# A change to a kernel

A Trainium2 kernel in raw Bass. Each change is traced through the code before it is run; then its result is given, and at the end why.

## The inputs

From the reference program:

~~~python
kernel_name = 'mk_adj_resnorm_d2_adj_r2_f394a6'
~~~

The reference program's inputs, by name, type and shape:

~~~text
x: float32 [8, 1024, 256]
adj: int32 [8, 1024, 1024]
L0_gnn_W: float32 [256, 256]
L0_gnn_b: float32 [256]
L0_gnn_attn: float32 [256, 256]
L1_gnn_attn_w: float32 [3, 512]
L1_gnn_attn_b: float32 [3]
L1_gnn_W1: float32 [3, 256, 1024]
L1_gnn_b1: float32 [3, 1024]
L1_gnn_W2: float32 [3, 1024, 256]
L1_gnn_b2: float32 [3, 256]
L1_gnn_g1: float32 [3, 256]
L1_gnn_beta1: float32 [3, 256]
L1_gnn_g2: float32 [3, 256]
L1_gnn_beta2: float32 [3, 256]
~~~

## The kernel

This version passes the check below. Parts that the changes do not touch are left out, as marked.

~~~python
from contextlib import ExitStack
import concourse.bass as bass
from concourse import mybir
P = 128
F32 = mybir.dt.float32
F32R = mybir.dt.float32r
BF16 = mybir.dt.bfloat16
I32 = mybir.dt.int32
ALU = mybir.AluOpType
ACT = mybir.ActivationFunctionType
KILO = 1024
MASKED = -1.0e30
# ... lines 13 to 15 left out
BANK = 512
# ... lines 17 to 20 left out
VS = 3
EARLY = 6
def shapes(x, w1):
    B, N, D = x.shape
    F = w1.shape[2]
# ... lines 26 to 32 left out
    for sem, value in waits:
# ... lines 34 to 40 left out
class Memory:
    ALIGN = 32
    def __init__(self, nc, ctx, x, w1):
        B, N, D, _, NT, KD, _ = shapes(x, w1)
# ... lines 45 to 51 left out
        first = -(-nc.sbuf_base // self.ALIGN) * self.ALIGN
        ctx.enter_context(nc.sbuf_tensor("arena", [P, (total + self.ALIGN) // 4], F32))
# ... lines 54 to 58 left out
        self.ident = self.place("ident", [P, P])
        self.A = ctx.enter_context(nc.psum_tensor("A", [P, BANK // P, BANK], F32))
        self.PT = ctx.enter_context(nc.psum_tensor("PT", [P, N], F32))
        self.Y = ctx.enter_context(nc.psum_tensor("Y", [P, BANK // P, D], F32))
        self.G = [self.PT[:, i * BANK:(i + 1) * BANK] for i in range(2)]
# ... lines 64 to 80 left out
def first_stage(nc, ctx, mem, x, adj, W, bias, attn, aw0, x1_dram, mask_dram, w1, s_next_x):
    B, N, D, _, NT, KD, _ = shapes(x, w1)
# ... lines 83 to 85 left out
    TC = BANK // P
# ... lines 87 to 91 left out
    def sb(name, shape, dt=F32, on="always"):
        return mem.place("a_" + name, shape, dt, on)
    def sem(name):
        return ctx.enter_context(nc.semaphore("a_" + name))
    ident = mem.ident
# ... lines 97 to 103 left out
    mv = sb("mv", [P, 2, 2])
    ve = sb("ve", [P, 2])
    rstd = sb("rstd", [P, 2])
    half = sb("half", [P, 1])
    eps = sb("eps", [P, 1])
# ... lines 109 to 128 left out
    xo = sb("xo", [P, 2, D], F32, "rows at work")
    aw = sb("aw", [P, 2, D], F32, "rows at work")
    prod = sb("prod", [P, 2, D], F32, "rows at work")
    S = [mem.A[:, 2 * i:2 * i + 2, :].rearrange("p a n -> p (a n)") for i in range(2)]
    PT = mem.PT
    O, J = (mem.Y[:, 2 * i:2 * i + 2, :].rearrange("p a d -> p (a d)") for i in range(2))
    s_id = sem("ident")
    s_idr = sem("ident_copies")
    s_half = sem("half")
# ... lines 138 to 271 left out
    def scalar(act, beside):
# ... lines 273 to 277 left out
        def proj_hi(b, par, p):
            part, c, k = p // (NC * KD), p % (NC * KD) // KD, p % KD
            act.wait_ge(s_mm, PJ * b + p + 1)
            src = bank(b, p)[:, :]
# ... lines 282 to 337 left out
    def vector(dve, beside):
# ... lines 339 to 347 left out
        def proj_lo(b, par, p):
            part, c, k = p // (NC * KD), p % (NC * KD) // KD, p % KD
            dve.wait_ge(s_phi, PJ * b + p + 1)
            src = bank(b, p)[:, :]
# ... lines 352 to 480 left out
    def tensor(pe, beside, line_copied):
# ... lines 482 to 490 left out
        def project(b, par, p, start):
# ... lines 492 to 499 left out
            if part == 0:
                for q in range(TC):
                    mm = pe.transpose(out[:, q * P:(q + 1) * P], xs[:, TC * c + q, k * P:(k + 1) * P], ident[:, :])
            elif part in (1, 2):
                src, w = (xT, wT) if part == 1 else (hT[par], at)
                pe.wait_ge(s_plo, PJ * b + NC * KD * (part - 1) + KD * (c + 1))
                cs, os = slice(c * BANK, (c + 1) * BANK), slice(k * P, (k + 1) * P)
                for i in range(KD):
                    mm = split_product(pe, out[:, :], (w[0][:, i, os], w[1][:, i, os]),
                                       (src[0][:, i, cs], src[1][:, i, cs]), i == 0, i == KD - 1)
            else:
                g = p % (NC * KD)
                for q in range(2):
                    ts = slice((2 * g + q) * P, (2 * g + q + 1) * P)
                    for i in range(KD):
                        o = out[:, q * D + i * P:q * D + (i + 1) * P]
                        pe.matmul(o, hT[par][0][:, i, ts], ident_r[:, :], start=True, stop=False)
                        mm = pe.matmul(o, hT[par][1][:, i, ts], ident_r[:, :], start=False, stop=True)
            mm.then_inc(s_mm, 1)
        def scores(b, par, j, start):
# ... lines 520 to 524 left out
            ts = slice(j * P, (j + 1) * P)
            for c in range(NC):
                cs = slice(c * BANK, (c + 1) * BANK)
                for k in range(KD):
                    mm = split_product(pe, S[j % 2][:, cs], (haT[par][0][:, k, ts], haT[par][1][:, k, ts]),
                                       (hT[par][0][:, k, cs], hT[par][1][:, k, cs]), k == 0, k == KD - 1)
            mm.then_inc(s_s, 1)
        def transpose_probs(b, j, start):
# ... lines 533 to 535 left out
            for g in range(2):
                if not start:
                    pe.wait_ge(s_tlo, 2 * n - 1 + g)
                for q in range(TC):
                    js = slice((TC * g + q) * P, (TC * g + q + 1) * P)
                    mm = pe.transpose(PT[:, js], t[j % 2][:, js], ident[:, :])
                mm.then_inc(s_tr, 1)
        def values(b, par, k, start):
# ... lines 544 to 553 left out
            for j in range(NT):
# ... lines 555 to 557 left out
                mm = pe.matmul(out[:, 0:D], hi[:, js], hn[par][1][:, j, :], start=False, stop=(j == NT - 1))
# ... lines 559 to 586 left out
def layer_buffers(nc, ctx, mem, x, w1, s_rows):
    B, N, D, F, NT, KD, KF = shapes(x, w1)
    L = Layers()
    def sb(name, shape, dt=F32, on="always"):
        return mem.place(name, shape, dt, on)
    def sem(name):
        return ctx.enter_context(nc.semaphore(name))
    LAYERS = w1.shape[0]
    DE = D + 2
    TC = BANK // P
    L.ident = mem.ident
    L.uv = mem.uv
    L.x = mem.x_rows
    L.A, L.G, L.Y, L.lines = mem.A, mem.G, mem.Y, mem.PT
    L.half = sb("half", [P, TC])
    L.minus = sb("minus", [P, TC])
    L.eps = sb("eps", [P, TC])
    L.ab = sb("ab", [P, LAYERS])
    L.ub = sb("ub", [P, 2, NT])
    L.vcol = sb("vcol", [P, NT])
    L.v8 = sb("v8", [P, VS, NT])
    L.v2 = sb("v2", [P, VS, NT])
    L.top = sb("top", [P, 2, NT])
    L.z = sb("z", [P, NT])
    L.small = sb("small", [P, 2, NT])
    L.m = sb("m", [P, NT])
    L.rcol = sb("rcol", [P, 2, NT])
    L.line = sb("line", [2 * NT, P])
    L.spare = sb("spare", [P, N], BF16)
    L.mask = [sb("mask0", [P, N], BF16)]
    mem.again("spare")
    L.early = sb("early", [P, TC, D])
    L.vrow = [sb("vrow0", [P, N], F32, "raw weights")]
    L.vrow.append(sb("vrow1", [P, N], F32, "xs"))
    L.mask += [sb(f"mask{i}", [P, N], BF16, "xs") for i in (1, 2)]
    L.t = sb("t", [P, NT, BANK], F32, "xT")
    L.rrow = sb("rrow", [P, 2, 2, BANK], F32, "weights")
    later = "adjacency and odd values"
    L.x_hi = [sb("x_hi0", [P, NT, DE], F32R, "even batch"), sb("x_hi1", [P, NT, DE], F32R, later)]
    L.x_lo = [sb("x_lo0", [P, NT, D], F32R, "even batch"), sb("x_lo1", [P, NT, D], F32R, later)]
    L.maskT = sb("maskT", [P, NT, BANK], BF16, "even batch")
    L.w = [sb(f"w{f}", [P, 4, D], F32R, "even batch" if f < EARLY else later) for f in range(KF)]
    L.x1 = sb("x1", [P, TC, D], F32, later)
    L.aw = sb("aw", [P, 2, D], F32, later)
    L.b1 = sb("b1", [P, LAYERS, KF], F32, later)
    L.b1_less = sb("b1_less", [P, LAYERS, KF], F32, later)
    L.g1 = sb("g1", [P, LAYERS, KD], F32, later)
    L.be1 = sb("be1", [P, LAYERS, KD], F32, later)
    L.b2 = sb("b2", [P, LAYERS, KD], F32, later)
    L.b2_parts = sb("b2_parts", [P, LAYERS, KD, 2], F32R, later)
    L.shift = sb("shift", [P, LAYERS, KD], F32, later)
    L.rinv = sb("rinv", [P, TC], F32, later)
    L.st = sb("st", [P, TC, 6], F32, later)
    L.mv = sb("mv", [P, TC, 2], F32, later)
    L.ve = sb("ve", [P, TC], F32, later)
    L.rstd = sb("rstd", [P, TC], F32, later)
    L.nm = sb("nm", [P, TC], F32, later)
    L.nmr = sb("nmr", [P, TC], F32, later)
    L.st2 = sb("st2", [P, TC, 6], F32, later)
    L.mv2 = sb("mv2", [P, TC, 2], F32, later)
    L.ve2 = sb("ve2", [P, TC], F32, later)
# ... lines 648 to 653 stand in the diff
    L.h_hi = sb("h_hi", [P, KD, BANK], F32R, "rows at work")
    L.h_lo = sb("h_lo", [P, KD, BANK], F32R, "rows at work")
    L.g = sb("g", [P, 2, BANK], F32, "probabilities transposed")
    L.g_hi = sb("g_hi", [P, G_RING, BANK], F32R, "probabilities transposed")
    L.g_lo = sb("g_lo", [P, G_RING, BANK], F32R, "probabilities transposed")
    L.xo = [sb("xo0", [P, TC, D], F32, "probabilities"), sb("xo1", [P, TC, D], F32, "odd keys")]
    L.prod = sb("prod", [P, 2, D], F32, "probabilities")
    L.g2 = sb("g2", [P, D], F32, "probabilities")
    L.be2 = sb("be2", [P, D], F32, "probabilities")
    L.s_consts = sem("consts")
    L.s_ones = sem("ones")
    L.s_columns = sem("columns")
    L.s_ab_in = sem("ab_in")
    L.s_b2 = sem("b2_parts")
    L.s_fold = sem("b2_folded")
    L.s_b1 = sem("b1_less")
    L.s_g2_in = sem("g2_in")
    L.s_aw_in = sem("aw_in")
    L.s_raw_in = sem("raw_in")
    L.s_raw_hi = sem("raw_hi")
    L.s_raw_lo = sem("raw_lo")
    L.s_split_out = sem("split_out")
    L.s_split_in = sem("split_in")
    L.s_x_hi = sem("x_hi")
    L.s_x_lo = sem("x_lo")
    L.s_vprep = sem("vprep")
    L.s_vlineT = sem("vlineT")
    L.s_vline = sem("vline")
    L.s_vline_out = sem("vline_out")
    L.s_vrow_in = [sem(f"vrow_in{i}") for i in range(2)]
    L.s_top = sem("top")
    L.s_cols = sem("cols")
    L.s_rlineT = sem("rlineT")
    L.s_rline = sem("rline")
    L.s_rline_out = sem("rline_out")
    L.s_rrow_in = [sem(f"rrow_in{i}") for i in range(2)]
    L.s_t = sem("t")
    L.s_tm = [sem(f"tm{i}") for i in range(4)]
    L.s_exp = sem("exp")
    L.s_lo = sem("lo")
    L.s_agg = sem("agg")
    L.s_rinv = sem("rinv")
    L.s_u = sem("u")
    L.s_st = sem("st")
    L.s_mv = sem("mv")
    L.s_rs = sem("rs")
    L.s_n1 = sem("n1")
    L.s_hT = sem("hT")
    L.s_h = sem("h")
    L.s_h_lo = sem("h_lo")
    L.s_ffn1 = sem("ffn1")
    L.s_gelu = sem("gelu")
    L.s_g_lo = sem("g_lo")
    L.s_ffn2 = sem("ffn2")
    L.s_st2 = sem("st2")
    L.s_mv2 = sem("mv2")
    L.s_rs2 = sem("rs2")
    L.s_n2 = sem("n2")
# ... lines 712 to 719 stand in the diff
    L.s_x_in = s_rows
    L.s_mask = [sem(f"mask_in{i}") for i in range(MASKS)]
    L.s_maskT = [sem(f"maskT_in{i}") for i in range(2)]
    L.s_maskT_out = [sem(f"maskT_out{i}") for i in range(2)]
# ... lines 724 to 730 left out
def graph_layers(nc, L, stage, x, rows, out, mask, turned, split, vline, rline, par):
    attn_w, attn_b, W1, b1, W2, b2, g1, be1, g2, be2 = par
    B, N, D, F, NT, KD, KF = shapes(x, W1)
    LAYERS = W1.shape[0]
    DE, TC = D + 2, BANK // P
    NCH = N // BANK
    C = B * NCH
    K = LAYERS * C
    NB = LAYERS * B
    HALF = NT // 2
    COLS = 7 * NCH
# ... lines 742 to 747 left out
    FIRST = 2 * NT
# ... lines 749 to 755 left out
    def layer_of(k):
        return k // C
    def new_layer(k):
        return k % C == 0
# ... lines 760 to 763 left out
    def split_at(k):
        f = k % C - 4
        return [f] if layer_of(k) < LAYERS - 1 and 0 <= f < KF else []
# ... lines 767 to 770 left out
    def tops_of(k):
        first = TC * k + FIRST - 1
        return [r for r in range(max(first, FIRST), first + TC) if r < NT * NB]
    def sync(sp):
# ... lines 775 to 845 left out
        def load_raw(layer, f):
            n = KF * layer + f
            if n > 0:
                sp.wait_ge(L.s_split_out, 16 * n)
            raw_weights(layer, f, L.x1 if layer > 0 else L.early, L.s_raw_in)
# ... lines 851 to 853 left out
        def load_split(layer, f):
            if f == 0:
                sp.wait_ge(L.s_split_out, 16 * KF * (layer + 1))
            if layer > 0:
                sp.wait_ge(L.s_ffn2, KF * (C * layer - 1) + f + 1)
# ... lines 859 to 863 left out
        def load_norm2(layer):
            if layer == 0:
                sp.wait_ge(stage.s_tr, 2 * SLOTS)
            else:
                sp.wait_ge(L.s_scaled, 2 * C * layer)
            sp.dma_start(L.g2[:, :], g2[layer].partition_broadcast(P)).then_inc(L.s_g2_in, 16)
            sp.dma_start(L.be2[:, :], be2[layer].partition_broadcast(P)).then_inc(L.s_g2_in, 16)
        def load_attention(layer):
            if layer > 1:
                sp.wait_ge(L.s_uv, 2 * TC * C * (layer - 1))
# ... lines 874 to 889 stand in the diff
        def columns():
            sp.wait_ge(stage.s_pv, SLOTS)
            with nc.allow_non_contiguous_dma("columns of the layers' vectors"):
                for dst, src in ((L.b1, b1), (L.g1, g1), (L.be1, be1), (L.b2, b2)):
                    for layer in range(LAYERS):
                        sp.dma_start(dst[:, layer, :], src[layer].rearrange("(k p) -> p k", p=P)).then_inc(L.s_columns, 16)
# ... lines 896 to 934 left out
        def rest():
# ... lines 936 to 939 left out
            for f in range(EARLY, KF):
                load_split(0, f)
            sp.wait_ge(L.s_tm[3], 32)
            load_norm2(0)
# ... lines 944 to 950 stand in the diff
                if k == 0:
                    load_r(2)
# ... lines 953 to 964 stand in the diff
                if arriving:
                    for f in range(3):
                        load_split(arriving, f)
                if k >= 2 and layer_of(k - 2) < LAYERS - 1:
                    store(k - 2)
                if k + 2 < K:
# ... lines 971 to 975 left out
                for f in split_at(k):
                    store_split(layer_of(k) + 1, f)
                if arriving:
                    for f in range(3, KF - 3):
# ... lines 980 to 984 left out
                if arriving:
                    load_split(arriving, KF - 3)
# ... lines 987 to 1003 stand in the diff
            pool.memset(L.x_hi[i][:, :, D:D + 1].bitcast(F32), 1.0).then_inc(L.s_ones, 1)
            pool.memset(L.x_hi[i][:, :, D + 1:DE].bitcast(F32), 0.0).then_inc(L.s_ones, 1)
        def v_prepare(n):
            slot = NCH * n % C
            both = L.uv[:, slot:slot + NCH, :, :]
            if n >= B:
                pool.wait_ge(L.s_uv, 2 * TC * (NCH * n + NCH - C))
# ... lines 1011 to 1019 left out
            pool.tensor_scalar(L.ub[:, n % 2, :].rearrange("p (c t) -> p c t", c=NCH), both[:, :, 0, :],
                               L.ab[:, n // B:n // B + 1], None, ALU.add).then_inc(L.s_vprep, 1)
# ... lines 1022 to 1027 left out
        def row_columns(n, part):
            done = COLS * n + COLS // NCH * part
# ... lines 1030 to 1044 left out
            pool.tensor_tensor(L.rcol[:, 0, cs], L.ub[:, n % 2, cs], L.m[:, cs], ALU.subtract).then_inc(L.s_cols, 1)
            pool.tensor_tensor(L.rcol[:, 1, cs], L.small[:, 1, cs], L.m[:, cs], ALU.subtract).then_inc(L.s_cols, 1)
        def deviation1(k):
# ... lines 1048 to 1050 left out
            pool.tensor_tensor(L.ve[:, :], L.mv[:, :, 1], L.eps[:, :], ALU.add).then_inc(L.s_rs, 1)
            pool.wait_ge(L.s_rs, 4 * k + 1)
            pool.tensor_tensor(L.rstd[:, :], L.ve[:, :], L.half[:, :], ALU.pow).then_inc(L.s_rs, 1)
            pool.tensor_tensor(L.nm[:, :], L.mv[:, :, 0], L.minus[:, :], ALU.mult).then_inc(L.s_rs, 1)
            pool.wait_ge(L.s_rs, 4 * k + 3)
            pool.tensor_tensor(L.nmr[:, :], L.nm[:, :], L.rstd[:, :], ALU.mult).then_inc(L.s_rs, 1)
        def deviation2(m):
            if m >= 1:
                pool.wait_ge(L.s_n2, TC * m)
            pool.wait_ge(L.s_mv2, TC * (m + 1))
            pool.tensor_tensor(L.ve2[:, :], L.mv2[:, :, 1], L.eps[:, :], ALU.add).then_inc(L.s_rs2, 1)
            pool.wait_ge(L.s_rs2, 4 * m + 1)
            pool.tensor_tensor(L.rstd2[:, :], L.ve2[:, :], L.half[:, :], ALU.pow).then_inc(L.s_rs2, 1)
# ... lines 1064 to 1074 stand in the diff
                pool.wait_ge(L.s_maskT[g // 2], 16 * (k + 1))
                pool.dma_start(L.t[:, 2 * g:2 * g + 2, :], L.maskT[:, 2 * g:2 * g + 2, :], accum_op=ALU.add).then_inc(L.s_tm[g], 16)
        def beside(slot):
            if slot == 0:
                pool.memset(L.half[:, :], -0.5).then_inc(L.s_consts, 1)
                pool.memset(L.eps[:, :], EPS).then_inc(L.s_consts, 1)
                pool.memset(L.minus[:, :], -1.0).then_inc(L.s_consts, 1)
# ... lines 1082 to 1097 left out
            if slot == LAST + 2:
                row_columns(1, 1)
                add_masks(0, range(1))
            if slot in (LAST + 3, LAST + 4, LAST + 5):
                g = slot - LAST - 2
                add_masks(0, range(g, g + 1))
            if slot == LAST + 7:
                add_masks(1, range(2))
        def rest():
            add_masks(1, range(2, 4))
            deviation1(0)
            pool.wait_ge(stage.s_pv, SLOTS)
            pool.wait_ge(stage.s_t, SLOTS)
# ... lines 1111 to 1117 stand in the diff
                    for part in range(NCH):
# ... lines 1119 to 1134 stand in the diff
            act.wait_ge(L.s_vlineT, n + 1)
            if n == 1:
                act.wait_ge(L.s_vline_out, 16)
            if n >= 2:
                act.wait_ge(L.s_rline_out, 16 * (n - 1))
            act.activation(L.line[0:NT, :], src, ACT.Copy).then_inc(L.s_vline, 1)
        def copy_r_line(n, src):
            act.wait_ge(L.s_rlineT, n + 1)
            act.wait_ge(L.s_vline_out, 16 * min(n + 2, NB))
            act.activation(L.line[:, :], src, ACT.Copy).then_inc(L.s_rline, 1)
# ... lines 1145 to 1153 left out
        def exps(k, j):
            n = NT * k + j
            bias = L.v2[:, k // 2 % VS, j:j + 1]
# ... lines 1157 to 1159 left out
            if n >= P_RING:
                act.wait_ge(L.s_agg, n - P_RING + 1)
            act.activation(L.pT[0][:, n % P_RING, :], L.t[:, j, :], ACT.Exp, bias=bias).then_inc(L.s_exp, 1)
# ... lines 1163 to 1168 stand in the diff
                act.wait_ge(stage.s_uv, 2 * SLOTS)
# ... lines 1170 to 1178 stand in the diff
                act.wait_ge(L.s_rs, 4 * (k + 1))
            act.activation(L.u[:, t, :], L.u[:, t, :], ACT.Identity, bias=L.nmr[:, t:t + 1],
                           scale=L.rstd[:, t:t + 1]).then_inc(L.s_n1, 1)
# ... lines 1182 to 1192 stand in the diff
            if new_layer(m) and f == 0:
                act.wait_ge(L.s_b1, 2 * (layer_of(m) + 1))
            act.wait_ge(L.s_ffn1, n + 1)
            if n == 0:
                act.wait_ge(stage.s_pv, SLOTS)
            if n >= 2:
                act.wait_ge(L.s_g_lo, n - 1)
            act.activation(L.g[:, n % 2, :], L.G[f % 2][:, :], ACT.Gelu, bias=bias).then_inc(L.s_gelu, 1)
            if n >= G_RING:
                act.wait_ge(L.s_ffn2, n - G_RING + 1)
            act.activation(L.g_hi[:, n % G_RING, :], L.G[f % 2][:, :], ACT.Gelu, bias=bias).then_inc(L.s_gelu, 1)
# ... lines 1204 to 1225 left out
        def rest():
            for j in range(6, NT):
# ... lines 1228 to 1249 stand in the diff
                        x_hi(k + 2)
                    if f == 3:
                        for n in v_made(k):
                            copy_v_line(n, L.A[0:NT, 2, 0:P])
                        for n in r_made(k):
                            copy_r_line(n, L.A[0:2 * NT, 0, 0:P])
                    if f in (5, 6) and k < K:
                        for t in (0, 1) if f == 5 else (2, 3):
                            n1(k, t)
                    if f == 1 and k < K:
                        for i in split_at(k):
                            raw_hi(layer_of(k) + 1, i)
# ... lines 1262 to 1267 stand in the diff
            n, s = r // NT, r % NT
            if s == 0:
# ... lines 1270 to 1274 left out
            dve.tensor_tensor_reduce(out=L.spare[:, :], in0=L.vrow[VROW_AT[n]][:, :], in1=L.mask[MASK_AT[r]][:, :], scale=1.0, scalar=LOWEST,
                                     op0=ALU.add, op1=ALU.max, accum_out=L.top[:, n % 2, s:s + 1]).then_inc(L.s_top, 1)
        def score(k, j):
# ... lines 1278 to 1285 left out
            dve.scalar_tensor_tensor(L.t[:, j, :], L.rrow[:, 0, k % 2, :], L.v8[:, k // 2 % VS, j:j + 1], L.rrow[:, 1, k % 2, :],
                                     ALU.add, ALU.max).then_inc(L.s_t, 1)
# ... lines 1288 to 1292 left out
        def sums(k):
# ... lines 1294 to 1301 left out
            for t in range(TC):
                dve.scalar_tensor_tensor(L.u[:, t, :], L.A[:, t, 0:D], L.rinv[:, t:t + 1], L.x[:, k // 2 % 2, TC * (k % 2) + t, :],
                                         ALU.mult, ALU.add).then_inc(L.s_u, 1)
        def stats1(k):
            n = TC * k
            for t in range(TC):
                dve.wait_ge(L.s_u, n + t + 1)
                dve.bn_stats(L.st[:, t, :], L.u[:, t, :]).then_inc(L.s_st, 1)
            if k >= 1:
                dve.wait_ge(L.s_rs, 4 * k)
            for t in range(TC):
                dve.wait_ge(L.s_st, n + t + 1)
                dve.bn_aggr(L.mv[:, t, :], L.st[:, t, :]).then_inc(L.s_mv, 1)
        def stats2(m):
            n = TC * m
            for t in range(TC):
                if t == 0:
# ... lines 1319 to 1325 stand in the diff
            if step == 0:
                dve.wait_ge(L.s_n2, TC * (m + 1))
                if new_layer(m):
                    dve.wait_ge(L.s_g2_in, 32 * (layer_of(m) + 1))
                dve.tensor_tensor(xo[:, :, :], xo[:, :, :], L.g2[:, :].unsqueeze(1).to_broadcast([P, TC, D]),
                                  ALU.mult).then_inc(L.s_scaled, 1)
                return
            dve.wait_ge(L.s_scaled, 2 * m + 1)
            dve.tensor_tensor(xo[:, :, :], xo[:, :, :], L.be2[:, :].unsqueeze(1).to_broadcast([P, TC, D]),
                              ALU.add).then_inc(L.s_scaled, 1)
        def projections(m, tiles):
            slot = m % C
            xo = L.xo[m % 2]
            if 0 in tiles:
                dve.wait_ge(L.s_scaled, 2 * (m + 1))
                if new_layer(m):
                    dve.wait_ge(L.s_aw_in, 32 * (layer_of(m) + 1))
# ... lines 1343 to 1349 left out
        def x_lo(j, half):
# ... lines 1351 to 1353 left out
            dve.tensor_tensor(L.x_lo[par][:, s:s + 2, :], L.x[:, par, s:s + 2, :], L.x_hi[par][:, s:s + 2, 0:D].bitcast(F32),
                              ALU.subtract).then_inc(L.s_x_lo, 1)
        def less_b2(layer):
            dve.wait_ge(L.s_fold, layer + 1)
            folded = L.Y[:, 0, 0:2 * KF].rearrange("p (f i) -> p f i", i=2)
            dve.scalar_tensor_tensor(L.b1_less[:, layer, :], folded[:, :, 0], -1.0, L.b1[:, layer, :], ALU.mult,
                                     ALU.add).then_inc(L.s_b1, 1)
            dve.wait_ge(L.s_b1, 2 * layer + 1)
            dve.scalar_tensor_tensor(L.b1_less[:, layer, :], folded[:, :, 1], -1.0, L.b1_less[:, layer, :], ALU.mult,
                                     ALU.add).then_inc(L.s_b1, 1)
        def h_lo(m):
            for i in range(KD):
                dve.wait_ge(L.s_h, 2 * (KD * m + i + 1))
                dve.tensor_tensor(L.h_lo[:, i, :], L.h[:, i, :], L.h_hi[:, i, :].bitcast(F32), ALU.subtract).then_inc(L.s_h_lo, 1)
        def g_lo(m, f):
            n = KF * m + f
# ... lines 1370 to 1398 stand in the diff
            dve.tensor_tensor(to[:, 0:4:2, :].bitcast(F32R), to[:, 0:4:2, :], to[:, 1:4:2, :],
                              ALU.subtract).then_inc(L.s_raw_lo, 1)
        def shifts():
            dve.wait_ge(L.s_columns, 16 * 4 * LAYERS)
            dve.tensor_copy(L.b2_parts[:, :, :, 0], L.b2[:, :, :]).then_inc(L.s_b2, 1)
            dve.wait_ge(L.s_b2, 1)
            dve.tensor_tensor(L.b2_parts[:, :, :, 1], L.b2[:, :, :], L.b2_parts[:, :, :, 0].bitcast(F32),
                              ALU.subtract).then_inc(L.s_b2, 1)
            dve.tensor_tensor(L.shift[:, :, :], L.be1[:, :, :], L.b2[:, :, :], ALU.add).then_inc(L.s_b2, 1)
# ... lines 1408 to 1442 left out
        def rest():
            p_lo(1, 0)
            sums(0)
# ... lines 1446 to 1454 stand in the diff
                    for j in range(LEAD, LEAD + 2):
                        p_lo(k, j)
                if old:
                    stats2(k - 2)
                if agg:
# ... lines 1460 to 1464 left out
                if agg:
                    p_lo(k, NT - 1)
                if k == 1:
# ... lines 1468 to 1476 stand in the diff
                        row_top(r)
# ... lines 1478 to 1485 stand in the diff
                        for j in SCORED[f]:
                            score(k + 1, j)
                    if k == 1 and f in (2, 3):
                        x_lo(2, f - 2)
                    if f in (2, 3) and old:
                        scaled(k - 2, f - 2)
                    if f in (4, 5) and k + 2 < K:
# ... lines 1493 to 1505 stand in the diff
                    if f == 3 and agg:
                        for i in split_at(k):
                            raw_lo(layer_of(k) + 1, i)
# ... lines 1509 to 1514 stand in the diff
            pe.wait_ge(L.s_vprep, 4 * n + 1)
            pe.transpose(dst, L.vcol[:, :], L.ident[:, :]).then_inc(L.s_vlineT, 1)
        def r_line(n, dst):
            pe.wait_ge(L.s_cols, COLS * (n + 1))
            pe.transpose(dst, L.rcol[:, :, :].rearrange("p a s -> p (a s)"), L.ident[:, :]).then_inc(L.s_rlineT, 1)
# ... lines 1520 to 1523 left out
                pe.wait_ge(L.s_rline, R_AT[slot] + 1)
        def transpose_n1(m):
# ... lines 1526 to 1536 stand in the diff
            if k == 0:
                pe.wait_ge(stage.s_t, SLOTS)
# ... lines 1539 to 1544 left out
            for j in range(NT):
                n = NT * k + j
                pe.wait_ge(L.s_lo, n + 1)
                for t in range(TC):
                    ts = slice(t * P, (t + 1) * P)
# ... lines 1550 to 1552 left out
                    mm = pe.matmul(L.A[:, t, 0:D], hi, L.x_lo[par][:, j, :], start=False, stop=(j == NT - 1))
                mm.then_inc(L.s_agg, 1)
# ... lines 1555 to 1563 left out
        def fold_b2(layer):
# ... lines 1565 to 1572 left out
            for f in range(KF):
                for part in range(2):
                    for i in range(KD):
                        mm = pe.matmul(L.Y[:, 0, 2 * f:2 * f + 2], w1_part(part, f, i), L.b2_parts[:, layer, i, :],
                                       start=(f == 0 and part == 0 and i == 0), stop=(f == KF - 1 and part == 1 and i == KD - 1))
            mm.then_inc(L.s_fold, 1)
        def up(m, f):
# ... lines 1580 to 1584 left out
            for i in range(KD):
                mm = split_product(pe, L.G[f % 2][:, :], (w1_part(0, f, i), w1_part(1, f, i)),
                                   (L.h_hi[:, i, :], L.h_lo[:, i, :]), i == 0, i == KD - 1)
            mm.then_inc(L.s_ffn1, 1)
        def down(m, f):
# ... lines 1590 to 1592 left out
            for t in range(TC):
                ts = slice(t * P, (t + 1) * P)
                hi, lo = L.g_hi[:, n % G_RING, ts], L.g_lo[:, n % G_RING, ts]
                pe.matmul(L.Y[:, t, :], hi, w2_part(0, f), start=False, stop=False)
                pe.matmul(L.Y[:, t, :], hi, w2_part(1, f), start=False, stop=False)
                mm = pe.matmul(L.Y[:, t, :], lo, w2_part(0, f), start=False, stop=last and t % 2 == 1)
            mm.then_inc(L.s_ffn2, 1)
# ... lines 1600 to 1604 left out
            if slot in R_AT:
                r_line(R_AT[slot], L.lines[0:2 * NT, 0:P])
        def rest():
# ... lines 1608 to 1614 stand in the diff
                    fold_b2(layer_of(k - 1))
                up(k - 1, 0)
                up(k - 1, 1)
                residual(k - 1)
                for f in range(KF):
                    if f + 2 < KF:
                        up(k - 1, f + 2)
                    if f == 1 and k < K:
                        pe.wait_ge(L.s_u, TC * (k + 1))
                        for n in v_made(k):
                            v_line(n, L.A[0:NT, 2, 0:P])
# ... lines 1626 to 1631 stand in the diff
    engines.sync, engines.gpsimd, engines.scalar, engines.vector, engines.tensor = sync, gpsimd, scalar, vector, tensor
    return engines
def program(nc, x, adj, L0_W, L0_b, L0_attn, attn_w, attn_b, W1, b1, W2, b2, g1, beta1, g2, beta2, out):
    B, N, D, _, NT, _, _ = shapes(x, W1)
    TC = BANK // P
    C = B * N // BANK
    layers = W1.shape[0]
    rows = nc.dram_tensor("rows", (layers * C * TC, P, D), F32, kind="Internal").ap()
    mask = nc.dram_tensor("mask", (B * NT, P, N), BF16, kind="Internal").ap()
    turned = nc.dram_tensor("turned", (C, 2, P, NT // 2, BANK), BF16, kind="Internal").ap()
# ... lines 1642 to 1652 left out
        L = layer_buffers(nc, ctx, mem, x, W1, s_rows)
# ... lines 1654 to 1698 left out
~~~

## The check

Each version is built for the chip and then run in the instruction-level simulator with its race detector on. The run must end, and the outputs must be finite and agree with the reference within bounds. A version can fail by a data race, a semaphore race, a deadlock, NaN or inf, wrong values, a read of memory that it has not written, or a refusal by the build. The simulator fills memory that was never written with NaN and refuses most reads of bytes that still belong to an earlier tile. The race detector takes semaphore waits and drains, with what follows from them, as order. Queue order serves between TensorE's matmuls and transposes, except in the row-tile case below; on another engine it does not order a compute instruction's write after an earlier compute instruction's read, whatever the distance. It also counts as data races, when nothing orders them, two engines on one PSUM bank and 32-partition quadrant, reads included; two matmuls from different row tiles of one tiling mode into one bank and quadrant; and two Pool instructions in which different Q7 cores both read or both write the same 16 partitions, the cores being counted from each operand's start partition. A wait on an engine's compute instruction covers its earlier compute instructions. Most reads of SBUF or PSUM bytes last written under another tensor's name are refused, padding included.

## Change 1, to the kernel above

~~~diff
--- before.py
+++ after.py
@@ -648,6 +648,12 @@
     L.rstd2 = sb("rstd2", [P, TC], F32, later)
     L.nm2 = sb("nm2", [P, TC], F32, later)
     L.nmr2 = sb("nmr2", [P, TC], F32, later)
+    L.st3 = sb("st3", [P, TC, 6], F32, later)
+    L.mv3 = sb("mv3", [P, TC, 2], F32, later)
+    L.ve3 = sb("ve3", [P, TC], F32, later)
+    L.rstd3 = sb("rstd3", [P, TC], F32, later)
+    L.nm3 = sb("nm3", [P, TC], F32, later)
+    L.nmr3 = sb("nmr3", [P, TC], F32, later)
     L.pT = [sb("pT_hi", [P, P_RING, BANK], F32R, "odd keys"), sb("pT_lo", [P, P_RING, BANK], F32R, "odd keys")]
     L.u = sb("u", [P, TC, D], F32, "odd keys")
     L.h = sb("h", [P, KD, BANK], F32, "rows at work")
@@ -712,8 +718,14 @@
     L.s_scaled = sem("scaled")
     L.s_uv = sem("uv")
     L.s_xst = sem("xst")
+    L.s_ost = [sem(f"ost{i}") for i in range(2)]
     L.s_x1_in = sem("x1_in")
+    L.s_x1b = sem("x1b")
     L.s_fin = sem("fin")
+    L.s_fin_st = sem("fin_st")
+    L.s_tail = sem("tail")
+    L.s_tail_rs = sem("tail_rs")
+    L.s_nmr = sem("tail_nmr")
     L.s_fin_mv = sem("fin_mv")
     L.s_fin_rs = sem("fin_rs")
     L.s_out = sem("out")
@@ -874,16 +886,15 @@
             for i in range(2):
                 sp.dma_start(L.aw[:, i, :], attn_w[layer, i * D:(i + 1) * D].partition_broadcast(P)).then_inc(L.s_aw_in, 16)
         def load_x1(m):
-            if m == K - C:
-                sp.wait_ge(L.s_split_out, 16 * KF * LAYERS)
-            else:
-                sp.wait_ge(L.s_fin, m - (K - C))
+            sp.wait_ge(L.s_split_out, 16 * KF * LAYERS)
             sp.dma_start(L.x1[:, :, :], rows[m - (K - C)]).then_inc(L.s_x1_in, 16)
         def store(m):
             xo = L.xo[m % 2]
             if layer_of(m) == LAYERS - 1:
-                sp.wait_ge(L.s_out, TC * (m - (K - C) + 1))
-                sp.dma_start(out[m - (K - C)], xo[:, :, :]).then_inc(L.s_xst, 16)
+                for t in range(0, TC, 2) if m == K - 1 else (0,):
+                    n = TC if m < K - 1 else 2
+                    sp.wait_ge(L.s_out, TC * (m - (K - C)) + t + n)
+                    sp.dma_start(out[m - (K - C)][:, t:t + n, :], xo[:, t:t + n, :]).then_inc(L.s_ost[m % 2], 16)
             else:
                 sp.wait_ge(L.s_scaled, 2 * (m + 1))
                 sp.dma_start(rows[m + C], xo[:, :, :]).then_inc(L.s_xst, 16)
@@ -944,7 +955,7 @@
             load_attention(1)
             follow()
         def follow():
-            for k in range(K + 2):
+            for k in range(K + 3):
                 tops = tops_of(k)
                 if k % 2 == 0 and k < K - 2:
                     load_x(k // 2 + 1)
@@ -953,12 +964,10 @@
                 if k + 1 < C:
                     for half in range(2):
                         store_maskT(k + 1, half)
-                if 2 <= k and layer_of(k - 2) == LAYERS - 1:
-                    load_x1(k - 2)
+                if k == K - C:
+                    load_x1(K - 1)
                 if k % 2 == 1 and k + 2 < K:
                     load_r(k + 2)
-                for f in split_at(k):
-                    load_raw(layer_of(k) + 1, f)
                 for r in tops[:2]:
                     load_mask(r + MASKS)
                 arriving = layer_of(k) if k < K and new_layer(k) else 0
@@ -987,17 +996,20 @@
                     load_split(arriving, KF - 2)
                 for r in tops[2:]:
                     load_mask(r + MASKS)
+                for f in split_at(k + 1):
+                    load_raw(layer_of(k + 1) + 1, f)
                 if arriving:
                     load_split(arriving, KF - 1)
                 if k + 2 < K:
                     load_maskT(k + 2, 1)
-                if k >= 2 and layer_of(k - 2) == LAYERS - 1:
-                    store(k - 2)
+                if k >= 3 and layer_of(k - 3) == LAYERS - 1:
+                    store(k - 3)
                 if 2 <= k <= K and new_layer(k - 1):
                     load_norm2(layer_of(k - 1))
                     if layer_of(k - 1) + 1 < LAYERS:
                         load_attention(layer_of(k - 1) + 1)
-            sp.wait_ge(L.s_xst, 16 * K)
+            for i in range(2):
+                sp.wait_ge(L.s_ost[i], 16 * (C // 2 + (i == (K - 1) % 2)))
         return beside, rest
     def gpsimd(pool):
         def ones(i):
@@ -1064,11 +1076,30 @@
             pool.tensor_tensor(L.nm2[:, :], L.mv2[:, :, 0], L.minus[:, :], ALU.mult).then_inc(L.s_rs2, 1)
             pool.wait_ge(L.s_rs2, 4 * m + 3)
             pool.tensor_tensor(L.nmr2[:, :], L.nm2[:, :], L.rstd2[:, :], ALU.mult).then_inc(L.s_rs2, 1)
+        def add_first_rows(m):
+            pool.wait_ge(L.s_scaled, 2 * (m + 1))
+            pool.dma_start(L.xo[m % 2][:, :, :], rows[m - (K - C)], accum_op=ALU.add).then_inc(L.s_fin, 16)
+        def last_deviations():
+            for n, mv, ve, rstd, done, first in ((0, L.mv2, L.ve2, L.rstd2, L.s_mv2, TC * (K - 1)),
+                                                 (1, L.mv3, L.ve3, L.rstd3, L.s_fin_mv, TC * (C - 1))):
+                for p in range(2):
+                    ts = slice(2 * p, 2 * p + 2)
+                    if p == 0:
+                        pool.wait_ge((L.s_n2, L.s_out)[n], first)
+                    pool.wait_ge(done, first + 2 * p + 2)
+                    pool.tensor_tensor(ve[:, ts], mv[:, ts, 1], L.eps[:, ts], ALU.add).then_inc(L.s_tail_rs, 1)
+                    pool.wait_ge(L.s_tail_rs, 4 * n + 2 * p + 1)
+                    pool.tensor_tensor(rstd[:, ts], ve[:, ts], L.half[:, ts], ALU.pow).then_inc(L.s_tail_rs, 1)
         def deviation3(i):
+            if i >= 1:
+                pool.wait_ge(L.s_out, TC * i)
             pool.wait_ge(L.s_fin_mv, TC * (i + 1))
-            pool.tensor_tensor(L.ve2[:, :], L.mv2[:, :, 1], L.eps[:, :], ALU.add).then_inc(L.s_fin_rs, 1)
-            pool.wait_ge(L.s_fin_rs, 2 * i + 1)
-            pool.tensor_tensor(L.rstd2[:, :], L.ve2[:, :], L.half[:, :], ALU.pow).then_inc(L.s_fin_rs, 1)
+            pool.tensor_tensor(L.ve3[:, :], L.mv3[:, :, 1], L.eps[:, :], ALU.add).then_inc(L.s_fin_rs, 1)
+            pool.wait_ge(L.s_fin_rs, 4 * i + 1)
+            pool.tensor_tensor(L.rstd3[:, :], L.ve3[:, :], L.half[:, :], ALU.pow).then_inc(L.s_fin_rs, 1)
+            pool.tensor_tensor(L.nm3[:, :], L.mv3[:, :, 0], L.minus[:, :], ALU.mult).then_inc(L.s_fin_rs, 1)
+            pool.wait_ge(L.s_fin_rs, 4 * i + 3)
+            pool.tensor_tensor(L.nmr3[:, :], L.nm3[:, :], L.rstd3[:, :], ALU.mult).then_inc(L.s_fin_rs, 1)
         def add_masks(k, groups):
             for g in groups:
                 pool.wait_ge(L.s_t, NT * k + 2 * g + 2)
@@ -1111,7 +1142,7 @@
             for i in range(2):
                 pool.wait_ge(stage.s_mst[i], 16 * SLOTS // 2)
             ones(1)
-            for k in range(1, K + 2):
+            for k in range(1, K + 1):
                 if k >= 2:
                     deviation2(k - 2)
                 if k % 2 == 0 and (k + 2) // 2 < NB:
@@ -1119,16 +1150,17 @@
                         row_columns((k + 2) // 2, part)
                 for n in v_made(k):
                     v_prepare(n)
-                if k + 1 < K:
-                    add_masks(k + 1, range(1))
                 if k < K:
                     deviation1(k)
                 if k + 1 < K:
-                    add_masks(k + 1, range(1, 3))
-                if k - 2 >= K - C:
+                    add_masks(k + 1, range(2))
+                if K - C <= k - 2 < K - 1:
+                    add_first_rows(k - 2)
+                if k + 1 < K:
+                    add_masks(k + 1, range(2, 4))
+                if K - C <= k - 2 < K - 1:
                     deviation3(k - 2 - (K - C))
-                if k + 1 < K:
-                    add_masks(k + 1, range(3, 4))
+            last_deviations()
         return beside, rest
     def scalar(act):
         def copy_v_line(n, src):
@@ -1163,6 +1195,7 @@
             act.activation(L.t[:, j, :], L.t[:, j, :], ACT.Exp, bias=bias).then_inc(L.s_exp, 1)
         def h(m, i):
             layer = layer_of(m)
+            src = L.G[i][:, :] if m < K - 1 else L.A[:, i, :]
             act.wait_ge(L.s_hT, KD * m + i + 1)
             if m == 0 and i == 0:
                 act.wait_ge(L.s_b2, 3)
@@ -1170,9 +1203,9 @@
                 for j in range(2):
                     act.wait_ge(stage.s_st[j], 16 * SLOTS // 2)
             if m >= 1:
-                act.wait_ge(L.s_ffn2, KF * m)
+                act.wait_ge(L.s_ffn1, KF * m)
             for dst in (L.h, L.h_hi):
-                act.activation(dst[:, i, :], L.G[i][:, :], ACT.Identity, bias=L.shift[:, layer, i:i + 1],
+                act.activation(dst[:, i, :], src, ACT.Identity, bias=L.shift[:, layer, i:i + 1],
                                scale=L.g1[:, layer, i:i + 1]).then_inc(L.s_h, 1)
         def n1(k, t):
             if t == 0:
@@ -1182,11 +1215,33 @@
         def n2(m):
             xo = L.xo[m % 2]
             act.wait_ge(L.s_rs2, 4 * (m + 1))
-            if m >= 2:
+            if m - 2 >= K - C:
+                act.wait_ge(L.s_ost[m % 2], 16 * ((m - 2 - (K - C)) // 2 + 1))
+            elif m >= 2:
                 act.wait_ge(L.s_xst, 16 * (m - 1))
             for t in range(TC):
                 act.activation(xo[:, t, :], L.Y[:, t, :], ACT.Identity, bias=L.nmr2[:, t:t + 1],
                                scale=L.rstd2[:, t:t + 1]).then_inc(L.s_n2, 1)
+        def final_norm(m):
+            i = m - (K - C)
+            xo = L.xo[m % 2]
+            act.wait_ge(L.s_fin_rs, 4 * (i + 1))
+            for t in range(TC):
+                act.activation(xo[:, t, :], xo[:, t, :], ACT.Identity, bias=L.nmr3[:, t:t + 1],
+                               scale=L.rstd3[:, t:t + 1]).then_inc(L.s_out, 1)
+        def last_rows():
+            xo = L.xo[(K - 1) % 2]
+            act.wait_ge(L.s_ost[(K - 1) % 2], 16 * (C // 2 - 1))
+            for p in range(2):
+                act.wait_ge(L.s_nmr, p + 1)
+                for t in (2 * p, 2 * p + 1):
+                    act.activation(xo[:, t, :], L.Y[:, t, :], ACT.Identity, bias=L.nmr2[:, t:t + 1],
+                                   scale=L.rstd2[:, t:t + 1]).then_inc(L.s_n2, 1)
+            for p in range(2):
+                act.wait_ge(L.s_nmr, 2 + p + 1)
+                for t in (2 * p, 2 * p + 1):
+                    act.activation(xo[:, t, :], xo[:, t, :], ACT.Identity, bias=L.nmr3[:, t:t + 1],
+                                   scale=L.rstd3[:, t:t + 1]).then_inc(L.s_out, 1)
         def gelu(m, f):
             n = KF * m + f
             bias = L.b1_less[:, layer_of(m), f:f + 1]
@@ -1228,22 +1283,21 @@
                 exps(0, j)
             for j in range(LEAD):
                 exps(1, j)
-            for k in range(1, K + 2):
-                ffn = k <= K
+            for k in range(1, K + 1):
                 for j in range(LEAD, NT):
                     if k < K:
                         exps(k, j)
                     if k == 1 and j == NT - 3:
                         for t in range(TC):
                             n1(0, t)
-                if ffn:
-                    for i in range(KD):
-                        h(k - 1, i)
+                for i in range(KD):
+                    h(k - 1, i)
                 if k >= 2:
                     n2(k - 2)
                 for f in range(KF):
-                    if ffn:
-                        gelu(k - 1, f)
+                    gelu(k - 1, f)
+                    if f == 2 and k - 3 >= K - C:
+                        final_norm(k - 3)
                     if f == 1 and k == 1:
                         x_hi(2)
                     if f == 2 and k + 2 < K:
@@ -1262,6 +1316,8 @@
                 if k + 1 < K:
                     for j in range(LEAD):
                         exps(k + 1, j)
+            final_norm(K - 2)
+            last_rows()
         return beside, rest
     def vector(dve):
         def row_top(r):
@@ -1319,7 +1375,7 @@
                     dve.wait_ge(L.s_ffn2, KF * (m + 1))
                 dve.bn_stats(L.st2[:, t, :], L.Y[:, t, :]).then_inc(L.s_st2, 1)
             for t in range(TC):
-                dve.wait_ge(L.s_st2, n + TC * max(0, m - (K - C)) + t + 1)
+                dve.wait_ge(L.s_st2, n + t + 1)
                 dve.bn_aggr(L.mv2[:, t, :], L.st2[:, t, :]).then_inc(L.s_mv2, 1)
         def scaled(m, step):
             xo = L.xo[m % 2]
@@ -1370,29 +1426,56 @@
             dve.wait_ge(L.s_gelu, 2 * (n + 1))
             dve.tensor_tensor(L.g_lo[:, n % G_RING, :], L.g[:, n % 2, :], L.g_hi[:, n % G_RING, :].bitcast(F32),
                               ALU.subtract).then_inc(L.s_g_lo, 1)
-        def final_sum(m):
-            i = m - (K - C)
-            xo = L.xo[m % 2]
-            dve.wait_ge(L.s_x1_in, 16 * (i + 1))
-            dve.wait_ge(L.s_scaled, 2 * (m + 1))
-            dve.tensor_tensor(xo[:, :, :], xo[:, :, :], L.x1[:, :, :], ALU.add).then_inc(L.s_fin, 1)
         def final_stats(m):
             i = m - (K - C)
             xo = L.xo[m % 2]
-            n = TC * i
-            dve.wait_ge(L.s_fin, i + 1)
+            dve.wait_ge(L.s_fin, 16 * (i + 1))
             for t in range(TC):
-                dve.bn_stats(L.st2[:, t, :], xo[:, t, :]).then_inc(L.s_st2, 1)
+                dve.bn_stats(L.st3[:, t, :], xo[:, t, :]).then_inc(L.s_fin_st, 1)
+            if i >= 1:
+                dve.wait_ge(L.s_fin_rs, 4 * i)
             for t in range(TC):
-                dve.wait_ge(L.s_st2, TC * (m + 1) + n + t + 1)
-                dve.bn_aggr(L.mv2[:, t, :], L.st2[:, t, :]).then_inc(L.s_fin_mv, 1)
-        def final_norm(m):
-            i = m - (K - C)
+                dve.wait_ge(L.s_fin_st, TC * i + t + 1)
+                dve.bn_aggr(L.mv3[:, t, :], L.st3[:, t, :]).then_inc(L.s_fin_mv, 1)
+        def first_rows_shifted():
+            dve.wait_ge(L.s_x1_in, 16)
+            dve.tensor_tensor(L.x1[:, :, :], L.x1[:, :, :], L.be2[:, :].unsqueeze(1).to_broadcast([P, TC, D]), ALU.add).then_inc(L.s_x1b, 1)
+        def last_rows():
+            m = K - 1
             xo = L.xo[m % 2]
-            dve.wait_ge(L.s_fin_rs, 2 * (i + 1))
-            for t in range(TC):
-                dve.tensor_scalar(xo[:, t, :], xo[:, t, :], L.mv2[:, t, 0:1], L.rstd2[:, t:t + 1], ALU.subtract,
-                                  ALU.mult).then_inc(L.s_out, 1)
+            dve.wait_ge(L.s_ffn2, KF * K)
+            for p in range(2):
+                for t in (2 * p, 2 * p + 1):
+                    dve.bn_stats(L.st2[:, t, :], L.Y[:, t, :]).then_inc(L.s_st2, 1)
+                for t in (2 * p, 2 * p + 1):
+                    dve.wait_ge(L.s_st2, TC * m + t + 1)
+                    dve.bn_aggr(L.mv2[:, t, :], L.st2[:, t, :]).then_inc(L.s_mv2, 1)
+                if p == 0:
+                    dve.wait_ge(L.s_n2, TC * m)
+            for p in range(2):
+                ts = slice(2 * p, 2 * p + 2)
+                dve.wait_ge(L.s_tail_rs, 2 * p + 2)
+                dve.scalar_tensor_tensor(L.nmr2[:, ts], L.mv2[:, ts, 0], -1.0, L.rstd2[:, ts], ALU.mult, ALU.mult).then_inc(L.s_nmr, 1)
+            for p in range(2):
+                ts = slice(2 * p, 2 * p + 2)
+                dve.wait_ge(L.s_n2, TC * m + 2 * p + 2)
+                dve.tensor_tensor(xo[:, ts, :], xo[:, ts, :], L.g2[:, :].unsqueeze(1).to_broadcast([P, 2, D]), ALU.mult).then_inc(L.s_tail, 1)
+                dve.wait_ge(L.s_tail, 2 * p + 1)
+                dve.wait_ge(L.s_x1b, 1)
+                dve.tensor_tensor(xo[:, ts, :], xo[:, ts, :], L.x1[:, ts, :], ALU.add).then_inc(L.s_tail, 1)
+            for p in range(2):
+                dve.wait_ge(L.s_tail, 2 * p + 2)
+                for t in (2 * p, 2 * p + 1):
+                    dve.bn_stats(L.st3[:, t, :], xo[:, t, :]).then_inc(L.s_fin_st, 1)
+                if p == 0:
+                    dve.wait_ge(L.s_out, TC * (C - 1))
+                for t in (2 * p, 2 * p + 1):
+                    dve.wait_ge(L.s_fin_st, TC * (C - 1) + t + 1)
+                    dve.bn_aggr(L.mv3[:, t, :], L.st3[:, t, :]).then_inc(L.s_fin_mv, 1)
+            for p in range(2):
+                ts = slice(2 * p, 2 * p + 2)
+                dve.wait_ge(L.s_tail_rs, 4 + 2 * p + 2)
+                dve.scalar_tensor_tensor(L.nmr3[:, ts], L.mv3[:, ts, 0], -1.0, L.rstd3[:, ts], ALU.mult, ALU.mult).then_inc(L.s_nmr, 1)
         def raw_lo(layer, f):
             to = L.x1 if layer > 0 else L.early
             dve.wait_ge(L.s_raw_hi, KF * layer + f + 1)
@@ -1446,9 +1529,9 @@
             p_lo(1, 1)
             stats1(0)
             p_lo(1, 2)
-            for k in range(1, K + 2):
+            for k in range(1, K + 1):
                 old = 2 <= k
-                agg, ffn, after = k < K, k <= K, k + 1 < K
+                agg, after = k < K, k + 1 < K
                 projected = old and layer_of(k - 2) < LAYERS - 1
                 tops = tops_of(k)
                 if agg:
@@ -1468,9 +1551,8 @@
                     shifts()
                     for r in tops_of(0):
                         row_top(r)
-                if ffn:
-                    h_lo(k - 1)
-                if ffn and new_layer(k - 1):
+                h_lo(k - 1)
+                if new_layer(k - 1):
                     less_b2(layer_of(k - 1))
                 if k > 1:
                     for r in tops[1:2]:
@@ -1478,8 +1560,7 @@
                 if agg:
                     sums(k)
                 for f in range(KF):
-                    if ffn:
-                        g_lo(k - 1, f)
+                    g_lo(k - 1, f)
                     if f == 1 and agg:
                         stats1(k)
                     if after:
@@ -1493,13 +1574,10 @@
                         x_lo(k + 2, f - 4)
                     if f >= 4 and projected:
                         projections(k - 2, (f - 4,))
-                    if old and not projected:
-                        if f == 4:
-                            final_sum(k - 2)
-                        if f == 5:
-                            final_stats(k - 2)
-                        if f == 7:
-                            final_norm(k - 2)
+                    if old and not projected and f == 6:
+                        final_stats(k - 2)
+                    if k == K and f == 4:
+                        first_rows_shifted()
                     if f in (6, 7) or k == 1 and f in (4, 5):
                         for r in tops[f - 4:f - 3]:
                             row_top(r)
@@ -1509,6 +1587,7 @@
                 if after:
                     for j in range(LEAD):
                         p_lo(k + 1, j)
+            last_rows()
         return beside, rest
     def tensor(pe):
         def v_line(n, dst):
@@ -1526,11 +1605,12 @@
             pe.wait_ge(L.s_n1, TC * (m + 1))
             if m == 0:
                 pe.wait_ge(stage.s_tlo, 2 * SLOTS)
-            else:
+            elif m < K - 1:
                 pe.wait_ge(L.s_gelu, 2 * KF * m)
             for i in range(KD):
+                dst = L.G[i] if m < K - 1 else L.A[:, i, :]
                 for t in range(TC):
-                    mm = pe.transpose(L.G[i][:, t * P:(t + 1) * P], L.u[:, t, i * P:(i + 1) * P], L.ident[:, :])
+                    mm = pe.transpose(dst[:, t * P:(t + 1) * P], L.u[:, t, i * P:(i + 1) * P], L.ident[:, :])
                 mm.then_inc(L.s_hT, 1)
         def aggregate(k):
             par = k // 2 % 2
@@ -1608,7 +1688,8 @@
             aggregate(0)
             aggregate(1)
             for k in range(1, K + 1):
-                transpose_n1(k - 1)
+                if k < K:
+                    transpose_n1(k - 1)
                 if 1 < k < K:
                     aggregate(k)
                 if new_layer(k - 1):
@@ -1626,6 +1707,8 @@
                     if f == 2:
                         for n in r_made(k):
                             r_line(n, L.A[0:2 * NT, 0, 0:P])
+                    if k == K - 1 and f == KF - 1:
+                        transpose_n1(K - 1)
                     down(k - 1, f)
         return beside, line_copied, rest
     engines = Engines()
~~~

### Trace

1. Hunks in order.
- Buffers `st3, mv3, ve3, rstd3, nm3, nmr3` join the region `later`.
- Semaphores `s_ost[2], s_x1b, s_fin_st, s_tail, s_tail_rs, s_nmr` are added.
- Sync: `load_x1` runs once, final stores use `s_ost` and lag three steps, the last store is split in two, `load_raw` moves one step earlier, and the end waits change.
- Pool: `add_first_rows` is an accumulating DMA into `xo`. `last_deviations` is new, `deviation3` uses its own buffers, and `add_masks` is regrouped.
- ScalarE: `h` waits on `s_ffn1` and reads `A` for m=K-1. `final_norm` and `last_rows` are new.
- VectorE: `final_sum` and the old `final_norm` go; `final_stats` uses `st3/mv3`; `first_rows_shifted` and `last_rows` are new.
- TensorE: `transpose_n1(K-1)` goes to `A` banks 0 and 1, before the last `down(K-2)`.

2. Sizes. `A` has 4 banks, so TC=4. `PT` and `Y` take the rest, with N=1024, D=256, KD=2, NT=8. The f tests up to 7 fit KF=8, and C=2B is even. The new buffers take 96+32+4×16 bytes, 256 when padded to 32. That growth is small and the region total is not printed.

3. `h`: does `s_ffn1 >= KF*m` protect `L.h`, `h_hi` and `G`? The order is `up(m-1,0)`, `up(m-1,1)`, `residual(m-1)`, then `up(m-1,2..7)`. The last `up` is later than the residual, and the Trainium skill's TensorE page says matmuls complete in program order. Count 8m therefore covers every reader of `h_hi`, `h_lo` and the residual. `down` reads `g_hi` and `g_lo`, not `h`, and `gelu` keeps its own `s_ffn2` wait. The narrower wait suffices.

4. `transpose_n1(K-1)`: is `A` free? It waits `s_n1 >= 4K`. ScalarE issues `n1(K-1)` at f=5,6 after `s_rs >= 4K`. That follows the stats, which follow `sums(K-1)`, the last VectorE reader of `A`. Line copies on ScalarE at f=3 precede `n1`. `h(K-1,0)` can read bank 0 while TensorE writes bank 1, which are different banks. `h(K-1,1)` waits for the second `s_hT`. Closed.

5. The `s_gelu` wait is skipped for K-1. Could `up(K-1,0)` overwrite `G[0]` under `gelu(K-2,6)`? `up` needs `h_hi/h_lo(K-1)`. ScalarE issues that `h` after all of `gelu(K-2)`, and a wait on it covers those. The waits of `up` are left out, but its operands exist only after `h(K-1)`. Circularity at f=7 of K-1: `n1` follows `gelu(K-2,6)`, which needs `up(K-2,6)`, issued at f=4. No cycle.

6. `add_first_rows(m)` waits `s_scaled >= 2(m+1)`, then adds `rows[i]` from DRAM into `xo[m%2]`. Accumulation is issued from GpSimd, as the Trainium skill's DMA page requires. Are the DRAM rows written? ScalarE waited for both `stage.s_st` before `h(0,0)`, and `s_scaled` descends from that. `final_stats` waits `s_fin >= 16(i+1)`. Could increment i+1 fill it? `deviation3(i)` blocks Pool on `s_fin_mv >= 4(i+1)` before the next such DMA, so only one is in flight.

7. Reuse of the third set. For i=0, `mv3` is fresh. For i=1, `st3` writes follow `s_fin >= 32`, whose DMA Pool issued after `s_fin_mv >= 4`, so `bn_aggr(0)` has read `st3`. `mv3` writes wait `s_fin_rs >= 4`. Pool writes `ve3/rstd3/nm3/nmr3` after `s_out >= 4`, so `final_norm` and Pool's own reads are over. The same values step by 4 up to i=C-2.

8. Progress in a middle step k of the last layer. VectorE `scaled(k-2)` is at f=2,3 and `final_stats(k-2)` at f=6. Pool between them needs scores j=0..3 of k+1. `SCORED` is left out, so nothing contrary is shown; with eight scores spread over f, those four precede f=6. Pool's masks g=2,3 follow `add_first_rows`, hence later scores cannot block `final_stats`. ScalarE `final_norm(k-3)` needs `deviation3` of Pool step k-1. No loop.

9. Output ring. `n2(m)` with m-2>=K-C waits for store m-2, issued in sync step m+1, while `n2(m)` is in ScalarE step m+2. The store needs `final_norm(m-2)` in ScalarE step m+1. For m=K-C+1 the wait is `s_xst >= 16(K-C)`, and exactly K-C such stores exist. Final waits: even parity C/2 and odd C/2+1, since store K-1 makes two DMAs. `range(K + 3)` reaches `store(K-1)` at k=K+2. All counts agree.

10. `x1`. `load_x1(K-1)` at k=K-C waits for every split store, so raw staging is drained. `first_rows_shifted` waits `s_x1_in` 16, adds `be2`, and increments `s_x1b`. The moved `load_raw` for f waits `s_split_out` 16n, whose preceding store is issued earlier, for f>=1 in the same sync step. At k=3 it loads layer 1, f=0 into `x1`, well after the stage is over. No later sync work needed by that store stands behind it.

11. VectorE `last_rows`, first half. `st2/mv2` are rewritten after `s_ffn2 >= KF*K`. Does that order them after Pool's `deviation2(K-2)`? The residual into `Y` must follow `n2(K-2)`'s reads (its wait is left out), and `n2` waits `s_rs2 >= 4(K-1)`. `nmr2` is rewritten after `s_n2 >= 4(K-1)` and `s_tail_rs`. Pool's `ve2/rstd2` writes also follow that `s_n2`. `s_tail_rs` values are 1,2,3,4 for n=0 and 5..8 for n=1, matching `2p+2` and `4+2p+2`.

12. Bank conflict in `Y`: ScalarE reads it after `s_nmr >= 1`. VectorE issues that increment after all four `bn_stats`, so its PSUM reads are complete. ScalarE first waited `s_ost` at 16(C/2-1), covering store K-3 on `xo[1]`.

13. Second half. Multiply, `s_tail` 2p+1, add `x1`, then `s_tail` 2p+2, then stats. `s_fin_st` starts at 4(C-1). `mv3` waits `s_out >= 4(C-1)`, given by `final_norm(K-2)`, which ScalarE issues before `last_rows`. `st3` reuse follows through `s_tail_rs`, since Pool had passed `deviation3(C-2)`. ScalarE's last pass waits `s_nmr` 3 and 4. Stores wait 4(C-1)+2 and +4 and read tiles that no engine still writes.

14. Values: x·g2 + (x1+be2) equals the old sum reordered. The bias `-mean*rstd` with scale `rstd` equals subtract then multiply. Rounding changes only slightly.

15. Weighing: no fault is found. The riskiest new access is the transpose into `A` banks 0 and 1; `pe.wait_ge(L.s_n1, TC * (m + 1))` closes it. Remaining doubt lies in left-out waits and `SCORED`. The forecast is a pass.

Verdict before the run: it passes the check (chance of passing: 85 in 100).

### Result

The version passed the check.

## Why change 1 passed

A near version failed with a semaphore race:

~~~text
SemaphoreRace: SP (I-2130) increments semaphore 196:xst from 736 to 752 and is not ordered after Activation (I-10894)'s wait for it >= 736, which can be met by SP (I-2128) (incremented it to 736) and also by this update: on hardware the wait may pass after either.
~~~

From that version to this one:

~~~diff
--- before.py
+++ after.py
@@ -719,4 +719,5 @@
     L.s_uv = sem("uv")
     L.s_xst = sem("xst")
+    L.s_ost = [sem(f"ost{i}") for i in range(2)]
     L.s_x1_in = sem("x1_in")
     L.s_x1b = sem("x1b")
@@ -894,5 +895,5 @@
                     n = TC if m < K - 1 else 2
                     sp.wait_ge(L.s_out, TC * (m - (K - C)) + t + n)
-                    sp.dma_start(out[m - (K - C)][:, t:t + n, :], xo[:, t:t + n, :]).then_inc(L.s_xst, 16)
+                    sp.dma_start(out[m - (K - C)][:, t:t + n, :], xo[:, t:t + n, :]).then_inc(L.s_ost[m % 2], 16)
             else:
                 sp.wait_ge(L.s_scaled, 2 * (m + 1))
@@ -955,5 +956,5 @@
             follow()
         def follow():
-            for k in range(K + 2):
+            for k in range(K + 3):
                 tops = tops_of(k)
                 if k % 2 == 0 and k < K - 2:
@@ -1008,5 +1009,6 @@
                     if layer_of(k - 1) + 1 < LAYERS:
                         load_attention(layer_of(k - 1) + 1)
-            sp.wait_ge(L.s_xst, 16 * (K + 1))
+            for i in range(2):
+                sp.wait_ge(L.s_ost[i], 16 * (C // 2 + (i == (K - 1) % 2)))
         return beside, rest
     def gpsimd(pool):
@@ -1214,5 +1216,7 @@
             xo = L.xo[m % 2]
             act.wait_ge(L.s_rs2, 4 * (m + 1))
-            if m >= 2:
+            if m - 2 >= K - C:
+                act.wait_ge(L.s_ost[m % 2], 16 * ((m - 2 - (K - C)) // 2 + 1))
+            elif m >= 2:
                 act.wait_ge(L.s_xst, 16 * (m - 1))
             for t in range(TC):
@@ -1228,5 +1232,5 @@
         def last_rows():
             xo = L.xo[(K - 1) % 2]
-            act.wait_ge(L.s_xst, 16 * (K - 2))
+            act.wait_ge(L.s_ost[(K - 1) % 2], 16 * (C // 2 - 1))
             for p in range(2):
                 act.wait_ge(L.s_nmr, p + 1)
~~~

The easiest place to break is the reuse of `xo[1]` by the new `last_rows`. ScalarE runs `final_norm(K - 2)` first, so SP may issue store K-2 while store K-3 is still in flight, before ScalarE passes its wait.

In the near version both stores raise `s_xst`, and ScalarE waits `16 * (K - 2)`. The message's 736 gives K = 48. Store 45 raises the count to 736 and store 46 raises it from 736 to 752, and SP waits on nothing that follows ScalarE's wait or the completion of store 45. The Trainium skill's DMA page gives the rule: DMAs in flight on one semaphore can fill each other's count. ScalarE could then overwrite `xo[1]` while store 45 still reads it.

Here `.then_inc(L.s_ost[m % 2], 16)` puts store 46 on `s_ost[0]`. `act.wait_ge(L.s_ost[(K - 1) % 2], 16 * (C // 2 - 1))` counts stores 45 and older odd ones. The next increments of `s_ost[1]` come from store 47, whose `s_out` wait needs the last normalisation, after that wait. The message and the page agree.

The near version also stops at `range(K + 2)`, so store K-1 is never issued and `16 * (K + 1)` cannot be reached. The message reports only the race, so that hang is read from the code; `range(K + 3)` and the new final waits remove it.

On a chip. No chip run of this version is shown, and a pass in the simulator leaves that open.

The trace in hindsight. The forecast was right. Steps 9 and 12 carry the real risk: 9 matches each wait to its store and counts the final values, 12 ties `16(C/2-1)` to store K-3. Neither asks whether store K-2, issued after `final_norm(K - 2)`, could meet the wait in place of store K-3, which is the question the near run poses. Step 15 instead named the transpose into `A` as the riskiest access. Step 8 rested on the left-out `SCORED`; steps 5 and 11 leaned on left-out waits of `up` and the residual. The pass settles those doubts for the simulator only.

To carry over. When a change lets a second store be issued before an engine waits for the first and not for the second, check that the two DMAs raise different semaphores, or that the second's increment is ordered after the wait or after the first's increments; the same holds for the next increment of the awaited semaphore.
